# A change to a kernel

A Trainium2 kernel in raw Bass. Each change is traced through the code before it is run; then its result is given, and at the end why.

## The inputs

From the reference program:

~~~python
kernel_name = 'mk_perceiver_d2_seqx_r4_59ca26'
~~~

The reference program's inputs, by name, type and shape:

~~~text
x: float32 [4, 256, 256]
ctx_1024: float32 [4, 4096, 256]
mask_BxSxS2_ik1: int32 [4, 256, 4096]
L0_xattn_Wq: float32 [1024, 256]
L0_xattn_bq: float32 [1024]
L0_xattn_Wk: float32 [1024, 256]
L0_xattn_bk: float32 [1024]
L0_xattn_Wv: float32 [1024, 256]
L0_xattn_bv: float32 [1024]
L0_xattn_Wo: float32 [256, 1024]
L0_xattn_bo: float32 [256]
L0_attn_in_w: float32 [1024, 256]
L0_attn_conv_w: float32 [512, 1, 4]
L0_attn_conv_b: float32 [512]
L0_attn_xproj_w: float32 [48, 512]
L0_attn_dt_w: float32 [512, 16]
L0_attn_dt_b: float32 [512]
L0_attn_A_log: float32 [512, 16]
L0_attn_D: float32 [512]
L0_attn_out_w: float32 [256, 512]
L0_ffn_norm_gamma: float32 [256]
L0_ffn_slot_norm_gamma: float32 [256]
L0_ffn_slot_embeds: float32 [8, 128, 256]
L0_ffn_w1: float32 [8, 256, 1024]
L0_ffn_b1: float32 [8, 1024]
L0_ffn_w2: float32 [8, 1024, 256]
L0_ffn_b2: float32 [8, 256]
L1_xattn_Wq: float32 [256, 256]
L1_xattn_bq: float32 [256]
L1_xattn_Wk: float32 [256, 256]
L1_xattn_bk: float32 [256]
L1_xattn_Wv: float32 [256, 256]
L1_xattn_bv: float32 [256]
L1_xattn_Wo: float32 [256, 256]
L1_xattn_bo: float32 [256]
L1_attn_Wq: float32 [256, 256]
L1_attn_bq: float32 [256]
L1_attn_Wk: float32 [256, 256]
L1_attn_bk: float32 [256]
L1_attn_Wv: float32 [256, 256]
L1_attn_bv: float32 [256]
L1_attn_Wo: float32 [256, 256]
L1_attn_bo: float32 [256]
L1_ffn_w_gate: float32 [768, 256]
L1_ffn_w_up: float32 [768, 256]
L1_ffn_w_down: float32 [256, 768]
~~~

## The kernel

This version passes the check below. Parts that the changes do not touch are left out, as marked.

~~~python
from collections import namedtuple
from contextlib import ExitStack
import concourse.bass as bass
from concourse import mybir
F32 = mybir.dt.float32
F32R = mybir.dt.float32r
BF16 = mybir.dt.bfloat16
I32 = mybir.dt.int32
ALU = mybir.AluOpType
ACT = mybir.ActivationFunctionType
AX = mybir.AxisListType
P = 128
BANK = 512
B = 4
S = 256
D = 256
S2 = 4096
KD = D // P
QT = S // P
# ... lines 20 to 22 left out
XN_DH = 16
XN_HEADS = 4
XN_GROUPS = D // XN_DH // XN_HEADS
FFN_I = 768
# ... lines 27 to 35 left out
    def sb(self, name, shape, dt=F32, scope=None, side=None):
        return (scope or self.ctx).enter_context(self.nc.sbuf_tensor(name, shape, dt, side=side))
# ... lines 38 to 49 left out
    k.PS = k.ctx.enter_context(k.nc.psum_tensor("psum", [P, 8, BANK], F32))
    k.ident = k.sb("identity", [P, P])
# ... lines 52 to 54 left out
    k.Y = k.sb("y_normed", [P, NT, D])
    k.YT = k.sb("y_transposed", [P, KD, TOK])
# ... lines 57 to 71 left out
    for engine in (k.pe, k.act, k.dve, k.pool):
# ... lines 73 to 80 left out
        last = k.dve.bn_aggr(k.mv[:, t, :], k.stats[:, t, :])
# ... lines 82 to 100 left out
def yt_dve(k, n):
    for g in range(NT // 4):
        k.dve.wait_ge(k.ln.yt_pe, 4 * n + KD * g + 1)
        k.dve.tensor_copy(k.YT[:, 0, 4 * g * P:4 * (g + 1) * P], k.PS[:, KD * g, :]).then_inc(k.ln.yt_dve, 1)
def yt_act(k, n):
    for g in range(NT // 4):
        k.act.wait_ge(k.ln.yt_pe, 4 * n + KD * g + 2)
        k.act.copy(k.YT[:, 1, 4 * g * P:4 * (g + 1) * P], k.PS[:, KD * g + 1, :]).then_inc(k.ln.yt_act, 1)
# ... lines 109 to 114 left out
        last = k.pe.matmul(out, l, r, start=(n == 0), stop=(n == len(terms) - 1))
# ... lines 116 to 120 left out
    def sb(name, shape, dt=F32):
        return k.sb("xw_" + name, shape, dt, scope)
# ... lines 123 to 142 left out
    t["peaks"], t["sums"] = sb("chunk_peaks", [P, 2, CH]), sb("piece_sums", [P, 2, XW_PIECES])
# ... lines 144 to 151 left out
def wide_sp(k, t, s, ctxT_in, ctxN_in):
    sp, d = k.sp, k.dram
    def load_words(b, c):
        sp.dma_start(t["raw"](b, c), d["ctxT"][b].rearrange("(k p) s -> p k s", p=P)[
            :, :, c * BANK:(c + 1) * BANK]).then_inc(ctxT_in[c], 16)
# ... lines 157 to 202 left out
def wide_pe(k, t, s, ctxT_in, ctxN_in):
    pe, PS, HK = k.pe, k.PS, XW_HK
# ... lines 205 to 288 left out
    for i in range(NT):
# ... lines 290 to 304 left out
        pe.wait_ge(s.row, 1)
# ... lines 306 to 309 left out
def wide_act(k, t, s, ctxT_in, ctxN_in):
    act, PS, d = k.act, k.PS, k.dram
# ... lines 312 to 316 left out
    def exponentials(i, piece):
# ... lines 318 to 322 left out
        act.activation(part, part, ACT.Exp, bias=t["neg"][:, i:i + 1],
                       accum_out=t["sums"][:, i % 2, piece:piece + 1]).then_inc(s.exp, 1)
# ... lines 325 to 349 left out
    for i in range(NT):
        if i == 1:
            act.wait_ge(s.row, 1)
# ... lines 353 to 364 left out
def wide_dve(k, t, s, ctxT_in, ctxN_in):
    dve, PS, HK = k.dve, k.PS, XW_HK
# ... lines 367 to 372 left out
    def scores(i):
        dve.wait_ge(s.filled, i + 1)
        dve.wait_ge(s.mask, 16 * (i + 1))
        for c in range(CH):
# ... lines 377 to 380 left out
            dve.tensor_reduce(t["peaks"][:, i % 2, c:c + 1], t["E"][:, i % 2, cols], AX.X, ALU.max).then_inc(s.peak, 1)
    def row_peak(i):
        dve.wait_ge(s.peak, CH * (i + 1))
        dve.tensor_reduce(t["neg"][:, i:i + 1], t["peaks"][:, i % 2, :], AX.X, ALU.max, negate=True).then_inc(s.neg, 1)
    def reciprocal_sum(i):
        dve.wait_ge(s.exp, XW_PIECES * (i + 1))
        dve.tensor_reduce(t["total"][:, i:i + 1], t["sums"][:, i % 2, :], AX.X, ALU.add).then_inc(s.total, 1)
# ... lines 388 to 399 left out
    def added(i):
        dve.wait_ge(s.o_pe, i + 1)
        dve.wait_ge(s.plus, i + 1)
        dve.tensor_tensor(k.X[:, i, :], k.X[:, i, :], PS[:, 7, 0:D], ALU.add).then_inc(s.x, 1)
# ... lines 404 to 425 left out
        last = dve.tensor_scalar(t["bvB"][:, h, :], k.ones[:], t["bv"][:, h:h + 1], None, ALU.mult)
# ... lines 427 to 429 left out
    dve.tensor_reduce(t["dot"][:], t["biases"][:], AX.X, ALU.add).then_inc(s.bias_dot, 1)
# ... lines 431 to 448 left out
    dve.tensor_scalar(t["small"][:], PS[:, 5, 0:NT], t["beta"][:, 0:1], -XW_SCALE, ALU.add, ALU.mult).then_inc(s.small, 1)
    dve.wait_ge(s.small, 1)
    dve.tensor_scalar(t["fill"][:], t["small"][:], XW_MASKED, None, ALU.add).then_inc(s.small, 1)
    for i in range(NT):
# ... lines 453 to 461 left out
        dve.tensor_tensor(t["rowC"][:], PS[:, 5, 0:D], t["bo"][:], ALU.add).then_inc(s.row, 1)
# ... lines 463 to 465 left out
def wide_pool(k, t, s, ctxT_in, ctxN_in):
# ... lines 467 to 472 left out
    k.pool.wait_ge(s.row, 1)
    for i in range(NT):
        k.pool.tensor_tensor(k.X[:, i, :], k.X[:, i, :], t["rowC"][:], ALU.add).then_inc(s.plus, 1)
# ... lines 476 to 482 left out
        for engine in (wide_sp, wide_act, wide_pe, wide_dve, wide_pool):
# ... lines 484 to 494 left out
    def sb(name, shape, dt=F32):
        return k.sb("ctx_" + name, shape, dt, scope)
    t = {"bk": sb("bk", [P, KD]), "wk2": sb("wk_words", [P, 2, KD, D], F32R), "wv2": sb("wv_words", [P, 2, KD, D], F32R),
         "minus": sb("minus_identity", [P, P], F32R), "chunk": sb("raw_weights", [P, KD, BANK]),
# ... lines 499 to 503 left out
def context_sems(k):
    s = k.sems("ctx", "weights words in0 in1 vp vc vs kp0 kp1 kr0 kr1 ks0 ks1 v_ones")
# ... lines 506 to 510 left out
        self.step, self.at = step, 0
# ... lines 512 to 515 left out
def context_sp(k, t, sems):
# ... lines 517 to 521 left out
    def fetch(i):
        for a in range(2):
            sp.dma_start(t["loaded"][:, i % 2, a, :, :], k.ctx_words[i // CH, a].rearrange("(k p) s -> p k s", p=P)[
                :, :, i % CH * BANK:(i % CH + 1) * BANK]).then_inc((s.in0, s.in1)[i % 2], 16)
# ... lines 526 to 544 left out
def context_pool(k, t, sems):
    s, pool = sems[0], k.pool
    pool.memset(t["V"][:, :, :, :, XN_DH], 1.0).then_inc(s.v_ones, 1)
    pool.tensor_scalar(t["minus"][:], k.ident[:], -1.0, None, ALU.mult).then_inc(s.words, 1)
    pool.wait_ge(s.weights, 48)
    for n, (w, w2) in enumerate(((t["wk"], t["wk2"]), (t["wv"], t["wv2"]))):
        pool.tensor_copy(w2[:, 0, :, :], w).then_inc(s.words, 1)
        pool.wait_ge(s.words, 2 * n + 2)
        pool.tensor_tensor(w2[:, 1, :, :], w, w2[:, 0, :, :].bitcast(F32), ALU.subtract).then_inc(s.words, 1)
def context_pe(k, t, sems, bank, free):
    s, kp, kr, ks = sems
    pe, PS = k.pe, k.PS
    def keys(i, m):
        if i == 0:
            pe.wait_ge(s.words, 5)
        free("keys", i, m)
        wait_chunk(pe, s, i)
        products(k, PS[:, bank("keys", i, m), :], [[t["wk2"][:, a, kd, m * P:(m + 1) * P] for a in range(2)] for kd in range(KD)],
                 [[t["words"][:, i % 2, a, kd, :] for a in range(2)] for kd in range(KD)]).then_inc(kp[m], 1)
# ... lines 564 to 630 left out
MX_DI, MX_N, MX_RANK, MX_TAPS = 512, 16, 16, 4
MX_DT, MX_PAD = MX_DI // P, MX_TAPS - 1
MX_HALF = 2 * S
MX_NQ = 2
# ... lines 635 to 637 left out
MX_MUL, MX_ADD, MX_SUM = 1, 2, 4
# ... lines 639 to 664 left out
def mx_sums(new):
    late = new - MX_SUM - 1
# ... lines 667 to 671 left out
    at = 0
# ... lines 673 to 686 left out
    MX_USE.update((use, r) for r, use in enumerate(MX_ORDER))
# ... lines 688 to 699 left out
    def sb(name, shape, dt=F32):
        return k.sb("mx_" + name, shape, dt, scope)
# ... lines 702 to 725 left out
    for at in (0, MX_COPY):
# ... lines 727 to 757 left out
def mixer_pe(k, t, s, ct, cs):
    pe, PS, DT = k.pe, k.PS, MX_DT
# ... lines 760 to 792 left out
    def spread(half, q, first):
        for j in range(first, first + MX_NQ):
            r = 2 * MX_NQ * (half * MX_NU + q) + j
            row = MX_RANK + q * MX_NQ + j % MX_NQ + MX_N * (j // MX_NQ)
# ... lines 797 to 851 left out
    act, PS, DT, d = k.act, k.PS, MX_DT, k.dram
# ... lines 853 to 937 left out
def mixer_dve(k, t, s, ct, cs):
    dve, PS, DT = k.dve, k.PS, MX_DT
    norm_dve(k, 1)
    yt_dve(k, 1)
    dve.tensor_tensor(t["pick"][:], k.ident[:, 0:MX_COPY], k.ident[:, MX_COPY:], ALU.add).then_inc(s.word_lo, 1)
# ... lines 943 to 945 left out
    for m in range(DT):
        u = t["U"][:, m, :].rearrange("p (b s) -> p b s", b=B)
        dve.wait_ge(s.xc, 2 * m + 2)
        dve.tensor_scalar(u, t["xpad"][:, m % 2, :, 0:S], t["conv_w"][:, m, 0:1], t["conv_b"][:, m:m + 1],
                          ALU.mult, ALU.add).then_inc(s.tap, 1)
        for j in range(1, MX_TAPS):
            dve.wait_ge(s.tap, MX_TAPS * m + j)
            dve.scalar_tensor_tensor(u, t["xpad"][:, m % 2, :, j:j + S], t["conv_w"][:, m, j:j + 1], u,
                                     ALU.mult, ALU.add).then_inc(s.tap, 1)
    def words(half):
# ... lines 956 to 975 left out
    def recur(i):
# ... lines 977 to 979 left out
        dve.tensor_tensor_scan(flat, t["decay"][i % MX_DECAYS].rearrange("p n t -> p (n t)"), flat, 0.0,
                               ALU.mult, ALU.add).then_inc(s.scan, 1)
# ... lines 982 to 988 left out
    def added(i):
        h = t["state"][:, i % MX_STATES, :, :]
        dve.wait_ge(s.cmul, i + 1)
        dve.tensor_tensor(h[:, 0, :], h[:, 0, :], h[:, 1, :], ALU.add).then_inc(s.cadd, 1)
    def gated(i):
# ... lines 994 to 998 left out
        dve.scalar_tensor_tensor(t["U"][:, m, tokens], t["U"][:, m, tokens], t["skip"][:, m:m + 1],
                                 PS[:, MX_Y, :], ALU.mult, ALU.add).then_inc(s.y, 1)
# ... lines 1001 to 1015 left out
    for tile in range(NT):
        dve.wait_ge(s.out, tile + 1)
        dve.tensor_tensor(k.X[:, tile, :], k.X[:, tile, :], PS[:, tile % 2, 0:D], ALU.add).then_inc(s.x, 1)
# ... lines 1019 to 1025 left out
        for engine in (mixer_sp, mixer_pool, mixer_act, mixer_pe, mixer_dve):
# ... lines 1027 to 1043 left out
    def sb(name, shape, dt=F32):
        return k.sb("moe_" + name, shape, dt, scope)
# ... lines 1046 to 1102 left out
def moe_pe(k, t, s):
    pe, PS = k.pe, k.PS
# ... lines 1105 to 1174 left out
    transposed(k.Y, NT, 4)
# ... lines 1176 to 1198 left out
def moe_act(k, t, s):
    act, PS, d = k.act, k.PS, k.dram
# ... lines 1201 to 1212 left out
    def fill_weights(e):
# ... lines 1214 to 1216 left out
        for b in range(B):
            cols = slice(b * S, (b + 1) * S)
# ... lines 1219 to 1231 left out
    for kind, tiles in enumerate((t["slots"], k.Y)):
# ... lines 1233 to 1241 left out
    for kind, dst in enumerate((t["slotsT"], k.YT)):
# ... lines 1243 to 1265 left out
def moe_dve(k, t, s):
    dve, PS = k.dve, k.PS
    def logits():
        return PS[:, 0:2, :].rearrange("p a n -> p (a n)")
    def fill_weights(e):
# ... lines 1271 to 1276 left out
        for b in range(B):
            f = t["fill"][:, e % 2, b * S:(b + 1) * S]
# ... lines 1279 to 1291 left out
    def shifted(e):
        if e == 0:
            dve.wait_ge(s.lpe, ME_E + 1)
        dve.tensor_tensor(t["mixT"][:, e, :], t["mixT"][:, e, :], logits(), ALU.add).then_inc(s.mix, 1)
# ... lines 1296 to 1325 left out
    def output(e, b):
# ... lines 1327 to 1329 left out
        dve.tensor_tensor(t["EO"][:, e, b, 0:D], PS[:, 6 + use % 2, 0:D], t["b2"][:], ALU.add).then_inc(s.go, 1)
# ... lines 1331 to 1339 left out
    for kind, (tiles, weight) in enumerate(((t["slots"], t["slot_gamma"]), (k.Y, t["gamma"]))):
# ... lines 1341 to 1343 left out
    for kind, dst in enumerate((t["slotsT"], k.YT)):
# ... lines 1345 to 1374 left out
def soft_moe(k, clear, late):
    with ExitStack() as scope:
# ... lines 1377 to 1380 left out
        narrow_early(k, late, s)
    k.nc.all_engine_barrier()
XN_PAIRS = XN_HEADS // 2 * XN_GROUPS
XN_W = 32
XN_KT = S2 // P
XN_STEPS = XN_KT // 2
XN_VW = XN_DH + 1
XN_VPAD = XN_W - XN_VW
XN_SPREAD = P // (D // XN_DH)
XN_HALF = P // 2
XN_SHIFT = 2 * XN_DH
XN_LOW = XN_SHIFT + 2
XN_ROWS = XN_LOW + XN_DH
XN_KEY_ROWS = ((0, 0), (XN_DH, 1), (XN_LOW, 0))
XN_QUERY_ROWS = ((0, 0), (XN_DH, 0), (XN_LOW, 1))
XN_SCALE = XN_DH ** -0.5
XN_N = B * XN_PAIRS
XN_TOP = CH * QT
XN_LEAD = 6
XN_KSLOTS, XN_KHALVES = 4, 2
# ... lines 1401 to 1406 left out
def narrow_before(n, step):
# ... lines 1408 to 1412 left out
    if n > XN_PAIRS and n % XN_PAIRS == 1 and step == 7:
        uses.append(("projected", n // XN_PAIRS - 1))
    if step == 14 and n + 1 < XN_N:
        uses.append(("shift", n + 1))
    return uses
XN_FIRST = [("normed", 0), ("query", 0), ("normed", 1), ("normed", 2), ("query", 1), ("shift", 0), ("query", 2), ("row", 0)]
XN_END = XN_W * (P // XN_W - 1)
XN_CHOSEN = 2
def narrow_numbers():
    uses = list(XN_FIRST)
    for n in range(XN_N):
        for step in range(XN_STEPS):
            uses += narrow_before(n, step) + [("exp", n, step, a) for a in range(2)]
    XN_USE.update((use, r) for r, use in enumerate(uses))
narrow_numbers()
# ... lines 1428 to 1433 stand in the diff
    return XN_PAIRS - (b == B - 1)
def narrow_parts(b):
    return (0, P), (1, P if b < B - 1 else XN_END)
def narrow_rows(a, first=0, last=XN_ROWS):
    return slice(a * XN_HALF + first, a * XN_HALF + last)
def narrow_load_keys(k, there, tile, n, half):
    b, pair = n // XN_PAIRS, n % XN_PAIRS
    cols = slice(half * S2 // XN_KHALVES, (half + 1) * S2 // XN_KHALVES)
    k.sp.wait_ge(k.ctx_sems[3][2 * pair // XN_PAIRS], 32 * CH * (b + 1))
    for a in range(2):
        head = slice((2 * pair + a) * XN_DH, (2 * pair + a + 1) * XN_DH)
        for at, word in XN_KEY_ROWS:
            k.sp.dma_start(tile[narrow_rows(a, at, at + XN_DH), cols], k.K_words[word, b, head, cols]).then_inc(there, 16)
def narrow_early(k, scope, s):
    k.xn_keys = k.sb("xn_k_words", [P, S2], F32, scope, "right")
    k.xn_keys_in = k.sem_row("xn_keys0_", XN_KHALVES)
    for there in (s.w1h, s.w1l, s.w2h, s.w2l):
        k.sp.wait_ge(there, ME_E)
    for half in range(XN_KHALVES):
        narrow_load_keys(k, k.xn_keys_in[half], k.xn_keys, 0, half)
def narrow_tiles(k, scope):
    def sb(name, shape, dt=F32):
        return k.sb("xn_" + name, shape, dt, scope)
# ... lines 1457 to 1478 stand in the diff
    sp, d = k.sp, k.dram
    vs = k.ctx_sems[0].vs
    Rd = k.nc.dram_tensor("rsum_rows", (B, D // XN_DH, S), F32, kind="Internal").ap()
    Qd = k.nc.dram_tensor("q_rows", (2, B, D, S), F32, kind="Internal").ap()
    def load_keys(n, half):
        narrow_load_keys(k, keys[n % XN_KSLOTS][half], t["K"][n % XN_KSLOTS], n, half)
    def store_queries(b):
        for word in range(2):
            if word:
# ... lines 1488 to 1492 left out
    def load_queries(b):
        sp.wait_ge(s.q_out, 32 * (b + 1))
        if b >= 2:
            sp.wait_ge(s.made, XN_USE["exp", XN_PAIRS * (b - 1) - 1, XN_STEPS - 1, 1] + 1)
        for at, word in XN_QUERY_ROWS:
            for a in range(2):
                sp.dma_start(t["Q"][narrow_rows(a, at, at + XN_DH), b % 2, :, :].bitcast(F32),
                             Qd[word, b].rearrange("(r a i) s -> a i r s", a=2, i=XN_DH)[a]).then_inc(s.q_in, 16)
    def load_values(n):
        sp.wait_ge(vs, 16 * CH * (n // XN_PAIRS + 1))
        sp.dma_start(t["V"][:, n % 2, 0:XN_KT * 2 * XN_VW].rearrange("p (c n) -> p c n", c=CH), k.V_all[n // XN_PAIRS, :, :, n % XN_PAIRS, :].rearrange(
            "c p n -> p c n")).then_inc(values[n % 2], 16)
    def head_rows(n):
        b, pair = n // XN_PAIRS, n % XN_PAIRS
# ... lines 1507 to 1512 left out
        for a in range(2):
            head = 2 * pair + a
            c, first = head * XN_DH // P, head * XN_DH % P
            for half in range(2):
                at = XN_W * (2 * half + a)
                sp.dma_start(t["O"][first:first + XN_DH, c, half, :], t["sums"][at:at + XN_DH, n % 2, :]
                             ).then_inc(s.o_in, 16)
                sp.dma_start(t["den"][head * XN_SPREAD:(head + 1) * XN_SPREAD, half, :],
                             t["sums"][at + XN_DH:at + XN_VW, n % 2, :].rearrange("o (e s) -> o e s", e=XN_SPREAD)
                             ).then_inc(s.den_in, 16)
    def spread_inverses(b):
        there = 2 * narrow_moved(b)
        sp.wait_ge(s.den, 2 * (b + 1))
        sp.dma_start(Rd[b, 0:there].rearrange("h (e s) -> (h e) s", e=XN_SPREAD), t["den"][0:there * XN_SPREAD, 0, :]
                     ).then_inc(s.r_out, 16)
        sp.wait_ge(s.r_out, 16 * (b + 1))
        for c in range(KD):
            heads = Rd[b, c * P // XN_DH:min((c + 1) * P // XN_DH, there)]
            n = heads.shape[0]
            sp.dma_start(t["rsum"][0:n * XN_DH, c, :], heads[:, None, :].to_broadcast([n, XN_DH, S])).then_inc(s.r_in, 16)
    for tile in t["K"]:
        for a in range(2):
            rows = narrow_rows(a, XN_SHIFT, XN_LOW)
            sp.dma_start(tile[rows, :].rearrange("p (c n) -> p c n", n=P),
                         k.ones[rows, None, :].to_broadcast([XN_LOW - XN_SHIFT, S2 // P, P])).then_inc(s.k_ones, 16)
# ... lines 1538 to 1546 left out
    for n in range(1, XN_KSLOTS):
# ... lines 1548 to 1557 left out
    for n in range(XN_N):
        if n < XN_N - 1:
            head_rows(n)
        if n + 2 < XN_N:
            sp.wait_ge(s.sum, XN_STEPS * (n + 1))
# ... lines 1563 to 1565 left out
        if n == XN_PAIRS or n == 2 * XN_PAIRS:
            load_queries(n // XN_PAIRS + 1)
        if n + XN_KSLOTS < XN_N:
            sp.wait_ge(s.made, XN_USE["exp", n, XN_STEPS - 1, 1] + 1)
            load_keys(n + XN_KSLOTS, 0)
            load_keys(n + XN_KSLOTS, 1)
        if n % XN_PAIRS == narrow_moved(n // XN_PAIRS) - 1:
            spread_inverses(n // XN_PAIRS)
def narrow_pool(k, t, sems):
# ... lines 1575 to 1578 left out
        if b:
            pool.wait_ge(s.q_out, 32 * b)
        pool.tensor_tensor(t["qw"][:, 1, :, :], t["qx"][:], t["qw"][:, 0, :, :].bitcast(F32), ALU.subtract
                           ).then_inc(s.qlo, 1)
    def zeros(b):
        if b >= 2:
            pool.wait_ge(s.made, XN_USE["exp", XN_PAIRS * (b - 1) - 1, XN_STEPS - 1, 1] + 1)
        for a in range(2):
            rows = narrow_rows(a, XN_SHIFT, XN_LOW)
# ... lines 1588 to 1593 stand in the diff
            pool.wait_ge(s.made, XN_USE["shift", m - 1] + 1)
        neg = t["neg"][:, m % 2, :].rearrange("p (q a) -> p q a", a=2)
        pool.tensor_copy(t["neg_words"][:, :, :, XN_SHIFT], neg).then_inc(s.words, 1)
        pool.wait_ge(s.words, 2 * m + 1)
        pool.tensor_tensor(t["neg_words"][:, :, :, XN_SHIFT + 1], neg, t["neg_words"][:, :, :, XN_SHIFT].bitcast(F32),
                           ALU.subtract).then_inc(s.words, 1)
    def halves(b):
        pool.wait_ge(s.o_in, 64 * (XN_PAIRS * b + narrow_moved(b)))
        if b:
            pool.wait_ge(s.made, XN_USE["projected", b - 1] + 1)
        if b < B - 1:
            pool.tensor_tensor(t["OT"], t["O"][:, :, 0, :], t["O"][:, :, 1, :], ALU.add).then_inc(s.halves, 1)
            return
        for c, rows in narrow_parts(b):
            last = pool.tensor_tensor(t["OT"][0:rows, c, :], t["O"][0:rows, c, 0, :], t["O"][0:rows, c, 1, :], ALU.add)
        last.then_inc(s.halves, 1)
    def choice():
        ident = k.ident[:].rearrange("p (h a w) -> p h a w", h=2, a=2)
        pool.tensor_tensor(t["choice"][:, 0, :, :], ident[:, 0, :, 0:XN_DH], ident[:, 1, :, 0:XN_DH], ALU.add
                           ).then_inc(s.choice, 1)
        ones = [ident[:, h, :, XN_DH:XN_VW].to_broadcast([P, 2, XN_DH]) for h in range(2)]
        pool.tensor_tensor(t["choice"][:, 1, :, :], ones[0], ones[1], ALU.add).then_inc(s.choice, 1)
# ... lines 1616 to 1620 left out
    zeros(0)
    zeros(1)
    query(0)
    pool.wait_ge(s.weights, 48)
    for c in range(KD):
        last = pool.tensor_scalar(t["bvB"][:, c, :], k.ones[:], t["bv"][:, c:c + 1], None, ALU.mult)
    last.then_inc(s.wide, 1)
    query(1)
    words(0)
    query(2)
    choice()
    for n in range(XN_N):
        if n == XN_QUERY_3:
            query(B - 1)
        if n % XN_PAIRS == 1 and 0 < n // XN_PAIRS < B - 1:
            pool.wait_ge(s.words, 2 * (n + 1))
            pool.wait_ge(s.plus, min(n - 1, NT))
            zeros(n // XN_PAIRS + 1)
        if n and n % XN_PAIRS == 0:
            halves(n // XN_PAIRS - 1)
# ... lines 1641 to 1648 stand in the diff
            pool.tensor_tensor(k.X[:, n - 1, :], k.X[:, n - 1, :], t["row"][:], ALU.add).then_inc(s.plus, 1)
        if n == CA_FOLD_BIASES:
            pool.wait_ge(k.ca_in, CA_LOADS)
            for c in range(KD):
                pool.tensor_scalar(t["bvB"][:, c, :], k.ones[:], k.ca_weights["bv"][:, c:c + 1], None, ALU.mult)
            pool.tensor_tensor(k.ca_weights["bqk"][:], k.ca_weights["bq"][:], k.ca_weights["bk"][:], ALU.mult
                               ).then_inc(k.cf.biases, 1)
    halves(B - 1)
def narrow_pe(k, t, sems):
    s, keys, values = sems
    pe, PS, W = k.pe, k.PS, XN_W
    K, Q = [tile[:].bitcast(F32R) for tile in t["K"]], t["Q"]
# ... lines 1661 to 1668 left out
        last = pe.matmul(PS[:, narrow_mix_bank(i), 0:D + 1], k.moe_mixT[:, e, i * P:(i + 1) * P],
                         k.moe_out[:, e, i // QT, :], start=(e == 0), stop=(e == ME_E - 1))
# ... lines 1671 to 1675 left out
    def normed(b):
        free("normed", b)
        pe.wait_ge(s.y, QT * (b + 1))
        for c in range(KD):
            for q in range(QT):
                at = (c * QT + q) * P
                last = pe.transpose(PS[:, narrow_bank("normed", b), at:at + P], k.Y[:, b * QT + q, c * P:(c + 1) * P],
                                    k.ident[:])
        last.then_inc(s.made, 1)
    def query(b):
# ... lines 1686 to 1689 left out
        for c in range(KD):
            for kd in range(KD):
                last = pe.matmul(PS[:, narrow_bank("query", b), c * S:(c + 1) * S], t["wq"][:, kd, c * P:(c + 1) * P],
                                 k.YT[:, kd, b * S:(b + 1) * S], start=(kd == 0), stop=(kd == KD - 1))
        last.then_inc(s.made, 1)
    def row_constant(_):
        free("row", 0)
        pe.wait_ge(s.wide, 1)
        pe.wait_ge(s.weights, 48)
        for c in range(KD):
            last = pe.matmul(PS[:, narrow_bank("row", 0), 0:D], t["bvB"][:, c, :], t["wo"][:, c, :], start=(c == 0),
                             stop=(c == KD - 1))
        last.then_inc(s.made, 1)
    def shift_rows(m):
        free("shift", m)
        pe.wait_ge(s.words, 2 * (m + 1))
        for q in range(QT):
            last = pe.matmul(PS[:, narrow_bank("shift", m), q * P:(q + 1) * P],
                             t["neg_words"][:, q, :, :].rearrange("p a r -> p (a r)"), t["ident"][:], start=True, stop=True)
# ... lines 1709 to 1712 left out
        for q in range(QT):
            for c in range(KD):
                last = pe.matmul(PS[:, narrow_bank("projected", b), q * D:(q + 1) * D], t["OT"][:, c, q * P:(q + 1) * P],
                                 t["wo"][:, c, :], start=(c == 0), stop=(c == KD - 1))
        last.then_inc(s.made, 1)
    between = {"normed": normed, "query": query, "row": row_constant, "shift": shift_rows, "projected": projected}
    def maxima_ready(x):
        m, i = x // XN_TOP, x % XN_TOP
        if x >= 2:
# ... lines 1722 to 1727 stand in the diff
            pe.wait_ge(s.q_in, 96 * (m // XN_PAIRS + 1))
        if i % (XN_TOP // XN_KHALVES) == 0:
# ... lines 1730 to 1737 stand in the diff
                         K[n % XN_KSLOTS][narrow_rows(a), kt * P:(kt + 1) * P],
                         Q[narrow_rows(a), n // XN_PAIRS % 2, n % XN_PAIRS, :], start=True, stop=True)
    def slots(n, step):
        x = XN_STEPS * n + step + XN_TOP + XN_LEAD
        more = x < XN_N * XN_TOP
        if step == 0:
            pe.wait_ge(s.taken, XN_USE["shift", n] + 1)
        for a in range(2):
# ... lines 1746 to 1749 left out
            if more:
                maxima(x, 1 - a).then_inc(s.top, 1)
            exponentials(n, step, a, 1).then_inc(s.made, 1)
    def weighted(n, step):
# ... lines 1754 to 1761 left out
        for half in range(2):
            for a in range(2):
                at = (2 * (2 * step + half) + a) * XN_VW
                j = 2 * half + a
                last = pe.matmul(PS[W * j:W * (j + 1), XN_ACC, 0:S], t["V"][:, n % 2, at:at + W],
                                 t["weights"][:, step % 4, a, half, :], start=(step == 0), stop=(step == XN_STEPS - 1),
# ... lines 1768 to 1775 left out
    pe.wait_ge(s.ident, 1)
    for x in range(XN_TOP + XN_LEAD):
# ... lines 1778 to 1781 left out
        if x == XN_TOP + XN_LEAD - 2:
            shift_rows(0)
        maxima_ready(x)
        for a in range(2):
            maxima(x, a).then_inc(s.top, 1)
# ... lines 1787 to 1791 left out
    for n in range(XN_N):
        for step in range(XN_STEPS):
# ... lines 1794 to 1796 left out
            if n == XN_N - 1 and step in CA_FOLD_STEPS:
                causal_fold_pe(k, CA_FOLD_STEPS.index(step), t["bvB"], s.top_read, XN_N * XN_TOP)
            if step >= 2:
                weighted(n, step - 2)
            elif n:
                weighted(n - 1, XN_STEPS + step - 2)
    def last_projected(c):
        if c == 0:
            pe.wait_ge(s.o, B)
        for q in range(QT):
            if c:
                pe.wait_ge(s.last_o, q + 1)
            last = pe.matmul(PS[:, q, 0:D], t["OT"][:, c, q * P:(q + 1) * P], t["wo"][:, c, :], start=(c == 0),
                             stop=(c == KD - 1))
            if c:
                last.then_inc(s.last_pe, 1)
    def chosen():
        pe.wait_ge(s.choice, 2)
        pe.wait_ge(k.cf.folded, CA_FOLDED)
        pe.wait_ge(s.acc, XN_N)
        for i in range(2):
            last = pe.matmul(PS[XN_END:, XN_CHOSEN, i * S:(i + 1) * S], t["choice"][:, i, :, :].rearrange("p a n -> p (a n)"),
                             t["sums"][:, (XN_N - 1) % 2, :], start=True, stop=True)
        last.then_inc(s.chosen, 1)
    for step in (XN_STEPS - 2, XN_STEPS - 1):
        weighted(XN_N - 1, step)
    pe.wait_ge(s.top_read, XN_N * XN_TOP)
    chosen()
# ... lines 1825 to 1829 left out
def narrow_act(k, t, sems):
    s, keys, values = sems
    act, PS = k.act, k.PS
# ... lines 1833 to 1839 left out
    def normed(b):
        act.copy(k.YT[:, :, b * S:(b + 1) * S], made("normed", b).rearrange("p (c s) -> p c s", c=KD)).then_inc(s.taken, 1)
    def query(b):
# ... lines 1843 to 1846 left out
        for c in range(KD):
            act.activation(t["qw"][:, 0, c, :], bank[:, c * S:(c + 1) * S], ACT.Identity, bias=t["bq"][:, c:c + 1])
        for c in range(KD):
            last = act.activation(t["qx"][:, c, :], bank[:, c * S:(c + 1) * S], ACT.Identity, bias=t["bq"][:, c:c + 1])
        last.then_inc(s.taken, 1)
    def row_constant(_):
        act.copy(t["row"][:], made("row", 0)[:, 0:D]).then_inc(s.taken, 1)
    def shift_rows(m):
        bank = made("shift", m)
        for a in range(2):
            rows = narrow_rows(a, XN_SHIFT, XN_LOW)
            last = act.copy(t["Q"][rows, m // XN_PAIRS % 2, m % XN_PAIRS, :], bank[rows, 0:S])
        last.then_inc(s.taken, 1)
    def projected(b):
        bank = made("projected", b)
        if b:
            act.wait_ge(s.x, b)
        act.copy(t["proj"].rearrange("p q d -> p (q d)"), bank).then_inc(s.taken, 1)
    between = {"normed": normed, "query": query, "row": row_constant, "shift": shift_rows, "projected": projected}
    def exponentials(n, step, a):
        at = XN_STEPS * n + step
        bank = made("exp", n, step, a)
        if a == 0 and at >= 4:
# ... lines 1870 to 1875 stand in the diff
            act.wait_ge(s.o_in, 64 * (n - 1))
            act.wait_ge(s.den_in, 64 * (n - 1))
        act.copy(t["sums"][:, n % 2, :], PS[:, XN_ACC, 0:S]).then_inc(s.acc, 1)
    root(0)
    act.copy(t["ident"][:], k.ident[:]).then_inc(s.ident, 1)
    normed(0)
    act.wait_ge(s.wq, 32)
    query(0)
    root(1)
    normed(1)
    root(2)
    normed(2)
    query(1)
    shift_rows(0)
    root(3)
    query(2)
    row_constant(0)
    for n in range(XN_N):
        for step in range(XN_STEPS):
            for kind, which in narrow_before(n, step):
# ... lines 1896 to 1901 stand in the diff
    act.activation(k.loaded[:, 0:1], k.zero[:], ACT.Sqrt)
    ffn_turned_act(k, 0)
def narrow_dve(k, t, sems):
    s, keys, values = sems
    dve, PS = k.dve, k.PS
# ... lines 1907 to 1912 stand in the diff
        dve.wait_ge(s.top_read, XN_TOP * (m + 1))
        if m >= 2:
            dve.wait_ge(s.words, 2 * (m - 1))
        dve.tensor_reduce(t["neg"][:, m % 2, :], t["peaks"][:, m % 2, :, :, :].rearrange("p q a c -> p (q a) c"), AX.X,
                          ALU.max, negate=True).then_inc(s.neg, 1)
    def inverted(b):
        den = t["den"][0:2 * narrow_moved(b) * XN_SPREAD, :, :]
        dve.wait_ge(s.den_in, 64 * (XN_PAIRS * b + narrow_moved(b)))
        dve.tensor_tensor(den[:, 0, :], den[:, 0, :], den[:, 1, :], ALU.add).then_inc(s.den, 1)
        dve.wait_ge(s.den, 2 * b + 1)
        dve.reciprocal(den[:, 0, :], den[:, 0, :]).then_inc(s.den, 1)
    def normalised(b):
        dve.wait_ge(s.r_in, 32 * (b + 1))
        dve.wait_ge(s.halves, b + 1)
        if b < B - 1:
            dve.tensor_tensor(t["OT"], t["OT"], t["rsum"][:], ALU.mult).then_inc(s.o, 1)
            return
        for c, rows in narrow_parts(b):
            last = dve.tensor_tensor(t["OT"][0:rows, c, :], t["OT"][0:rows, c, :], t["rsum"][0:rows, c, :], ALU.mult)
        last.then_inc(s.o, 1)
    def projected(b):
# ... lines 1934 to 1936 left out
        dve.tensor_tensor(x, x, t["proj"], ALU.add).then_inc(s.x, 1)
# ... lines 1938 to 1940 left out
    def mixed(i):
# ... lines 1942 to 1944 left out
        dve.scalar_tensor_tensor(k.X[:, i, :], PS[:, narrow_mix_bank(i), 0:D], k.moe_mix_r[:, i:i + 1],
                                 k.X[:, i, :], ALU.mult, ALU.add).then_inc(s.mixed, 1)
        dve.wait_ge(s.mixed, i + 1)
        dve.bn_stats(k.stats[:, i, :], k.X[:, i, :]).then_inc(s.stats, 1)
    def normed(b):
# ... lines 1950 to 1957 left out
        for i in tiles:
            dve.tensor_scalar(k.Y[:, i, :], k.X[:, i, :], k.mv[:, i, 0:1], k.rstd[:, i:i + 1], ALU.subtract,
# ... lines 1960 to 1969 left out
    for x in range(XN_N * XN_TOP):
# ... lines 1971 to 1975 left out
        if x % XN_TOP == XN_TOP - 1:
            shift(x // XN_TOP)
        n, step = (x - XN_TOP - XN_LEAD) // XN_STEPS, (x - XN_TOP - XN_LEAD) % XN_STEPS
        if n > 0 and n % XN_PAIRS == 0 and step == 11:
            inverted(n // XN_PAIRS - 1)
        if n > XN_PAIRS and n % XN_PAIRS == 1 and step == 3:
            normalised(n // XN_PAIRS - 1)
        if n > XN_PAIRS and n % XN_PAIRS == 1 and step == 10:
            projected(n // XN_PAIRS - 1)
# ... lines 1985 to 1991 left out
    inverse = t["rsum"][XN_END:, KD - 1, :]
    dve.wait_ge(s.chosen, 1)
    for q in range(QT):
        cols = slice(q * P, (q + 1) * P)
        dve.reciprocal(inverse[:, cols], PS[XN_END:, XN_CHOSEN, S + q * P:S + (q + 1) * P]).then_inc(s.last_den, 1)
        dve.wait_ge(s.last_den, q + 1)
        dve.tensor_tensor(t["OT"][XN_END:, KD - 1, cols], PS[XN_END:, XN_CHOSEN, cols], inverse[:, cols],
                          ALU.mult).then_inc(s.last_o, 1)
    dve.wait_ge(s.plus, NT)
    for q in range(QT):
        i = (B - 1) * QT + q
        dve.wait_ge(s.last_pe, q + 1)
        dve.tensor_tensor(k.X[:, i, :], k.X[:, i, :], PS[:, q, 0:D], ALU.add).then_inc(s.x, 1)
# ... lines 2005 to 2011 left out
        for engine in (narrow_sp, narrow_pool, narrow_pe, narrow_act, narrow_dve):
# ... lines 2013 to 2017 left out
FFN_W_SIZE = FFN_I * D // P
def place_ffn_weights(k):
    room, late = k.moe_out[:].rearrange("p e b d -> p (e b d)"), k.moe_mixT[:].rearrange("p e s -> p (e s)")
    parts = [room[:, i * FFN_W_SIZE:(i + 1) * FFN_W_SIZE] for i in range(5)]
# ... lines 2022 to 2024 left out
    k.ffn_downT = late[:, XN_LATE:XN_LATE + FFN_W_SIZE].rearrange("p (k n) -> p k n", n=D)
    steps = room[:, 5 * FFN_W_SIZE:5 * FFN_W_SIZE + 6 * FFN_BLOCKS].rearrange("p (a n b) -> p a n b", a=2, n=3)
# ... lines 2027 to 2034 left out
    dve, flat, step, inverse = k.dve, k.ffn_flat[n], k.ffn_steps[0][:, n, :], k.ffn_steps[1][:, n, :]
    blocks = flat.rearrange("p (a c) -> p a c", c=FFN_BLOCK)
    dve.wait_ge(k.fw_load[n], 16)
    dve.tensor_reduce(step, blocks, AX.X, ALU.max, apply_absolute_value=True).then_inc(k.fw.peak, 1)
# ... lines 2039 to 2042 left out
def ffn_rounded_dve(k, n):
    dve, flat, step, inverse = k.dve, k.ffn_flat[n], k.ffn_steps[0][:, n, :], k.ffn_steps[1][:, n, :]
# ... lines 2045 to 2049 left out
    dve.tensor_scalar(flat, flat, FFN_ROUND, None, ALU.add).then_inc(k.fw.raised, 1)
# ... lines 2051 to 2057 left out
def ffn_turned_pe(k, n):
    w = k.ffn_weights[n]
    for i in range(FFN_TURNS):
# ... lines 2061 to 2063 left out
        for j in range(FFN_TURN_ROWS):
            last = k.pe.transpose(k.PS[:, FFN_TURN_BANK + i, j * P:(j + 1) * P], w[:, r0 + j, c * P:(c + 1) * P], k.ident[:])
# ... lines 2066 to 2073 left out
CA_HIDDEN = -3.0e38
# ... lines 2075 to 2087 left out
def causal_early(k, scope):
    def sb(name, shape):
        return k.sb("ca_" + name, shape, F32, scope, "right")
    k.ca_weights = {n: sb(n, [P, KD, D + (n == "wv")]) for n in ("wq", "wk", "wv", "wo")}
    k.ca_weights.update({n: sb(n, [P, KD]) for n in ("bq", "bk", "bv", "bqk", "cq")})
    k.ca_weights.update({"row": sb("row", [P, D]), "both": sb("both_biases", [P, 1])})
    k.ca_in = k.semaphore("ca_weights")
    k.cf = k.sems("caf", "biases pe folded")
def causal_early_sp(k):
# ... lines 2097 to 2102 left out
    k.sp.dma_start(k.ca_weights["row"][:], k.dram["L1_attn_bo"].rearrange("(a d) -> a d", a=1).partition_broadcast(P)
                   ).then_inc(k.ca_in, 16)
def causal_fold_pe(k, part, bvB, top_read, tops):
    pe, PS, w = k.pe, k.PS, k.ca_weights
    if part == 0:
        pe.wait_ge(top_read, tops)
# ... lines 2109 to 2114 left out
        for i, (left, right) in enumerate((("wq", "bk"), ("wk", "bq"))):
# ... lines 2116 to 2131 left out
def causal_fold_dve(k):
    dve, PS, w = k.dve, k.PS, k.ca_weights
# ... lines 2134 to 2136 left out
    dve.tensor_tensor(w["row"][:], w["row"][:], PS[:, 1, 0:D], ALU.add).then_inc(k.cf.folded, 1)
    dve.tensor_scalar(w["wv"][:, :, D], PS[:, 3, 0:KD], CA_SCALE, None, ALU.mult).then_inc(k.cf.folded, 1)
    dve.tensor_scalar(w["cq"][:], PS[:, 3, KD:2 * KD], CA_SCALE, None, ALU.mult).then_inc(k.cf.folded, 1)
    dve.tensor_scalar(w["both"][:], PS[:, 3, 2 * KD:2 * KD + 1], CA_SCALE, None, ALU.mult).then_inc(k.cf.folded, 1)
def causal_tiles(k, scope):
    def sb(name, shape, dt=F32):
        return k.sb("ca_" + name, shape, dt, scope)
    return {"G": k.ca_weights["wq"], "H": k.ca_weights["wv"], "cq": k.ca_weights["cq"], "row": k.ca_weights["row"],
            "both": k.ca_weights["both"], "causal": sb("causal", [P, 2 * P]), "q": sb("q", [P, KD, TOK]),
            "V": sb("v", [P, NT, D + 1]), "A": sb("weights", [P, NT, S]), "AT": sb("weights_transposed", [P, NT, S]),
            "neg": sb("neg_max", [P, NT]), "total": sb("sum", [P, NT]), "rsum": sb("rsum", [P, NT])}
def causal_sems(k):
    return k.sems("ca", "cleared mask q_pe q v_pe v score_pe masked neg exp rsum at_pe at o_pe plus x")
def causal_pool(k, t, s):
# ... lines 2151 to 2156 left out
    k.pool.tensor_scalar(t["causal"][:], t["causal"][:], t["both"][:, 0:1], None, ALU.add).then_inc(s.mask, 1)
    for i in range(NT):
        k.pool.wait_ge(k.ln.y, 3 * NT + i + 1)
        k.pool.tensor_tensor(k.X[:, i, :], k.X[:, i, :], t["row"][:], ALU.add).then_inc(s.plus, 1)
def causal_pe(k, t, s):
    pe, PS = k.pe, k.PS
    def queries(half):
        for c in range(KD):
# ... lines 2165 to 2170 left out
            for kd in range(KD):
                last = pe.matmul(PS[:, ca_query_bank(half, c), :], t["G"][:, kd, c * P:(c + 1) * P],
                                 k.YT[:, kd, half * BANK:(half + 1) * BANK], start=(kd == 0), stop=(kd == KD - 1))
            last.then_inc(s.q_pe, 1)
    def values(i):
# ... lines 2176 to 2181 left out
        for kd in range(KD):
            last = pe.matmul(PS[:, ca_bank(CA_V, i), 0:D + 1], k.YT[:, kd, i * P:(i + 1) * P], t["H"][:, kd, :],
# ... lines 2184 to 2186 left out
        keys, at = ca_keys(i), (i - i % QT) * P
# ... lines 2188 to 2237 left out
    act, PS = k.act, k.PS
# ... lines 2239 to 2268 left out
def causal_dve(k, t, s):
    dve, PS = k.dve, k.PS
    def masked(i):
# ... lines 2272 to 2274 left out
        dve.scalar_tensor_tensor(t["A"][:, i, 0:keys], PS[:, ca_bank(CA_S, i), 0:keys], t["V"][:, i, D:D + 1],
                                 t["causal"][:, 2 * P - keys:], ALU.add, ALU.add).then_inc(s.masked, 1)
# ... lines 2277 to 2282 left out
    def inverted(half):
        tiles = slice(half * CA_HT, (half + 1) * CA_HT)
        dve.wait_ge(s.exp, CA_HT * (half + 1))
        dve.reciprocal(t["rsum"][:, tiles], t["total"][:, tiles]).then_inc(s.rsum, 1)
    def outputs(i):
        dve.wait_ge(s.o_pe, i + 1)
        dve.wait_ge(s.plus, i + 1)
        dve.wait_ge(s.rsum, i // CA_HT + 1)
        dve.scalar_tensor_tensor(k.X[:, i, :], PS[:, ca_bank(CA_O, i), 0:D], t["rsum"][:, i:i + 1], k.X[:, i, :], ALU.mult,
                                 ALU.add).then_inc(s.x, 1)
# ... lines 2293 to 2318 left out
        for engine in (causal_pool, causal_pe, causal_act, causal_dve):
# ... lines 2320 to 2331 left out
    def sb(name, shape, dt=F32):
        return k.sb("ml_" + name, shape, dt, scope)
# ... lines 2334 to 2338 left out
def mlp_sems(k):
    return k.sems("ml", "round down_pe down gate_pe gate up_pe up peak_y peak_gate peak_up peak_act peak_out top diagonal "
# ... lines 2341 to 2343 left out
    pe, PS = k.pe, k.PS
# ... lines 2345 to 2400 left out
    act, PS = k.act, k.PS
# ... lines 2402 to 2443 left out
def mlp_dve(k, t, s):
    dve, PS = k.dve, k.PS
# ... lines 2446 to 2448 left out
    def scale_of(n, parts, there, of=None):
        dve.wait_ge(there, parts)
        dve.tensor_reduce(t["top"][:, n:n + 1], peak[:, n, 0:parts], AX.X, ALU.max).then_inc(s.top, 1)
        dve.wait_ge(s.top, n + 1)
        if n:
            dve.wait_ge(s.most_pe, n)
        dve.tensor_scalar(t["diagonal"][:], k.ident[:], t["top"][:, n:n + 1], None, ALU.mult).then_inc(s.diagonal, 1)
# ... lines 2456 to 2530 left out
    for i in range(NT):
        dve.wait_ge(s.out, i + 1)
        dve.scalar_tensor_tensor(k.X[:, i, :], PS[:, i, 0:D], scales[:, 4, 0:1], k.X[:, i, :], ALU.mult,
                                 ALU.add).then_inc(s.x, 1)
# ... lines 2535 to 2538 left out
        for engine in (mlp_pe, mlp_act, mlp_dve):
# ... lines 2540 to 2593 left out
~~~

## The check

Each version is built for the chip and then run in the instruction-level simulator with its race detector on. The run must end, and the outputs must be finite and agree with the reference within bounds. A version can fail by a data race, a semaphore race, a deadlock, NaN or inf, wrong values, a read of memory that it has not written, or a refusal by the build. The simulator fills memory that was never written with NaN and refuses most reads of bytes that still belong to an earlier tile.

## Change 1, to the kernel above

~~~diff
--- before.py
+++ after.py
@@ -1428,6 +1428,12 @@
 def narrow_bank(*use):
     return XN_EXP_BANK + XN_USE[use] % XN_EXP_BANKS
 XN_LATE = 24 * S
+XN_LIFT_EVERY, XN_LIFT_AT, XN_LIFTS = 4, 2, 2
+XN_LOWEST = -3.0e38
+def narrow_lifted(x):
+    return x >= XN_TOP + XN_LEAD and x // XN_TOP % XN_PAIRS >= 2 and x % XN_LIFT_EVERY == XN_LIFT_AT
+XN_LIFTED = [x for x in range(XN_N * XN_TOP) if narrow_lifted(x)]
+XN_LIFT_OF = {x: i for i, x in enumerate(XN_LIFTED)}
 def narrow_mix_bank(i):
     return 3 if i in (1, 3, 5) else XN_ACC
 def narrow_moved(b):
@@ -1457,22 +1463,23 @@
     t = {"wq": sb("wq", [P, KD, D]), "bq": sb("bq", [P, KD]), "wo": sb("wo", [P, KD, D]),
          "bo": sb("bo", [P, D]), "bv": sb("bv", [P, KD]), "bvB": sb("bv_all_columns", [P, KD, P]),
          "row": sb("row_constant", [P, D]), "qx": sb("q_whole", [P, KD, S]), "qw": sb("q_words", [P, 2, KD, S], F32R),
-         "Q": sb("q_stack", [P, 2, XN_PAIRS, S], F32R),
+         "Q": sb("q_stack", [P, 2, XN_PAIRS, S], F32R), "minus": sb("q_minus", [P, XN_PAIRS, P], F32R),
          "K": [k.xn_keys] + [sb(f"k_words{i}", [P, S2]) for i in range(1, XN_KSLOTS)], "V": sb("v", [P, 2, XN_KT * 2 * XN_VW + XN_VPAD]),
          "peaks": sb("peaks", [P, 2, QT, 2, CH]),
          "neg": sb("neg_max", [P, 2, QT * 2]), "neg_words": sb("neg_words", [P, QT, 2, XN_HALF], F32R),
-         "choice": sb("choice", [P, 2, 2, XN_DH]), "ident": sb("identity_words", [P, P], F32R), "sums": sb("sums", [P, 2, S]),
-         "den": sb("denominators", [P, 2, S // XN_SPREAD]), "rsum": sb("rsum_by_channels", [P, KD, S])}
+         "choice": sb("choice", [P, 2, 2, XN_DH]), "ident": sb("identity_words", [P, P], F32R), "den": sb("denominators", [P, 2, S // XN_SPREAD]), "rsum": k.Y[:, 0:KD, :]}
+    t["lift"] = k.YT[:, :, 0:2 * S].rearrange("p i (a s) -> p i a s", a=2)
     late = k.moe_mixT[:].rearrange("p e s -> p (e s)")
     t["weights"] = late[:, 0:16 * S].rearrange("p (i a t s) -> p i a t s", i=4, a=2, t=2)
     t["O"] = late[:, 16 * S:20 * S].rearrange("p (c i s) -> p c i s", c=KD, i=2)
     t["OT"] = late[:, 20 * S:22 * S].rearrange("p (c s) -> p c s", c=KD)
+    t["sums"] = late[:, XN_LATE + FFN_W_SIZE:XN_LATE + FFN_W_SIZE + 2 * S].rearrange("p (i s) -> p i s", i=2)
     t["proj"] = late[:, 22 * S:24 * S].rearrange("p (q d) -> p q d", q=QT)
     return t
 def narrow_sems(k):
     s = k.sems("xn", "mix_pe mix_r mixed stats aggr root rstd y wq k_ones weights pads zeros made taken qlo q_out q_in top top_read "
                      "neg words sum acc o_in den_in r_out r_in halves den ident o wide row plus x "
-                     "choice chosen last_den last_o last_pe")
+                     "choice chosen last_den last_o last_pe minus lift")
     return s, [k.xn_keys_in] + [k.sem_row(f"xn_keys{slot}_", XN_KHALVES) for slot in range(1, XN_KSLOTS)], k.sem_row("xn_values", 2)
 def narrow_sp(k, t, sems):
     s, keys, values = sems
@@ -1588,6 +1595,17 @@
             pool.tensor_copy(t["Q"][rows, b % 2, :, :].rearrange("p r s -> p (r s)"),
                              k.zero[rows, 0:1].to_broadcast([XN_LOW - XN_SHIFT, XN_PAIRS * S])).then_inc(s.zeros, 1)
             pool.wait_ge(s.zeros, 2 * b + a + 1)
+    def minus(b, earlier, done):
+        pool.wait_ge(earlier, done)
+        pool.wait_ge(s.q_in, 96 * (b + 1))
+        pool.wait_ge(s.zeros, 2 * (b + 1))
+        if b:
+            pool.wait_ge(s.top, 2 * XN_TOP * XN_PAIRS * b)
+        for a in range(2):
+            rows = narrow_rows(a)
+            pool.tensor_scalar(t["minus"][rows, :, :], t["Q"][rows, b % 2, :, 0:P].bitcast(F32), -1.0, None, ALU.mult
+                               ).then_inc(s.minus, 1)
+            pool.wait_ge(s.minus, 2 * b + a + 1)
     def words(m):
         pool.wait_ge(s.neg, m + 1)
         if m:
@@ -1641,8 +1659,11 @@
         if n == 0:
             pool.wait_ge(s.taken, XN_USE["row", 0] + 1)
             pool.tensor_tensor(t["row"][:], t["row"][:], t["bo"][:], ALU.add).then_inc(s.row, 1)
+            minus(0, s.row, 1)
         if n + 1 < XN_N:
             words(n + 1)
+        if n % XN_PAIRS == XN_PAIRS - 2 and n // XN_PAIRS < B - 1:
+            minus(n // XN_PAIRS + 1, s.words, 2 * (n + 2))
         if 1 <= n <= NT:
             pool.wait_ge(s.row, 1)
             pool.wait_ge(s.y, n)
@@ -1722,6 +1743,8 @@
             pe.wait_ge(s.top_read, x - 1)
         elif x == 1:
             pe.wait_ge(s.mixed, XN_MIX_TILES)
+        if i == 0 and m % XN_PAIRS == 2:
+            pe.wait_ge(s.minus, 2 * (m // XN_PAIRS + 1))
         if i == 0 and m % XN_PAIRS == 0:
             pe.wait_ge(s.zeros, 2 * (m // XN_PAIRS + 1))
             pe.wait_ge(s.k_ones, 16 * 2 * XN_KSLOTS)
@@ -1730,8 +1753,14 @@
             pe.wait_ge(keys[m % XN_KSLOTS][i * XN_KHALVES // XN_TOP], 96 * (m // XN_KSLOTS + 1))
     def maxima(x, a):
         m, c, q = x // XN_TOP, x % XN_TOP // QT, x % QT
-        return pe.matmul(PS[:, 2 * (x % 2) + a, :], Q[narrow_rows(a), m // XN_PAIRS % 2, m % XN_PAIRS, q * P:(q + 1) * P],
-                         K[m % XN_KSLOTS][narrow_rows(a), c * BANK:(c + 1) * BANK], start=True, stop=True)
+        queries = Q[narrow_rows(a), m // XN_PAIRS % 2, m % XN_PAIRS, q * P:(q + 1) * P]
+        keys_of = K[m % XN_KSLOTS][narrow_rows(a), c * BANK:(c + 1) * BANK]
+        if not narrow_lifted(x):
+            return pe.matmul(PS[:, 2 * (x % 2) + a, :], queries, keys_of, start=True, stop=True)
+        negated = t["minus"][narrow_rows(a), m % XN_PAIRS, :]
+        pe.matmul(PS[:, 2 * (x % 2) + a, 0:S], queries, keys_of[:, 0:S], start=True, stop=True)
+        pe.matmul(PS[:, 2 * (x % 2) + a, S:], queries, keys_of[:, S:], start=True, stop=False)
+        return pe.matmul(PS[:, 2 * (x % 2) + a, S:], negated, keys_of[:, 0:S], start=False, stop=True)
     def exponentials(n, step, a, half):
         kt = 2 * step + half
         return pe.matmul(PS[:, narrow_bank("exp", n, step, a), half * S:(half + 1) * S],
@@ -1870,6 +1899,12 @@
             act.wait_ge(s.sum, at - 3)
         act.activation(t["weights"][:, step % 4, a, :, :], bank.rearrange("p (t s) -> p t s", t=2), ACT.Exp,
                        scale=XN_SCALE).then_inc(s.taken, 1)
+    def lifted(x):
+        i = XN_LIFT_OF[x]
+        act.wait_ge(s.top, 2 * (x + 1))
+        if i >= XN_LIFTS:
+            act.wait_ge(s.top_read, XN_LIFTED[i - XN_LIFTS] + 1)
+        act.activation(t["lift"][:, i % XN_LIFTS, :, :], PS[:, 2 * (x % 2):2 * (x % 2) + 2, S:], ACT.Relu).then_inc(s.lift, 1)
     def accumulated(n):
         act.wait_ge(s.sum, XN_STEPS * (n + 1))
         if n >= 2:
@@ -1896,6 +1931,8 @@
                 between[kind](which)
             for a in range(2):
                 exponentials(n, step, a)
+            if XN_STEPS * n + step + XN_TOP + XN_LEAD in XN_LIFT_OF:
+                lifted(XN_STEPS * n + step + XN_TOP + XN_LEAD)
             if step == 1 and n:
                 accumulated(n - 1)
     accumulated(XN_N - 1)
@@ -1907,6 +1944,15 @@
     def maxima(x):
         m, c, q = x // XN_TOP, x % XN_TOP // QT, x % QT
         dve.wait_ge(s.top, 2 * (x + 1))
+        if narrow_lifted(x):
+            i = XN_LIFT_OF[x]
+            dve.wait_ge(s.lift, i + 1)
+            for a in range(2):
+                last = dve.tensor_tensor_reduce(t["lift"][:, i % XN_LIFTS, a, :], PS[:, 2 * (x % 2) + a, 0:S],
+                                                t["lift"][:, i % XN_LIFTS, a, :], 1.0, XN_LOWEST, ALU.add, ALU.max,
+                                                t["peaks"][:, m % 2, q, a, c:c + 1])
+            last.then_inc(s.top_read, 1)
+            return
         dve.tensor_reduce(t["peaks"][:, m % 2, q, :, c], PS[:, 2 * (x % 2):2 * (x % 2) + 2, :], AX.X, ALU.max
                           ).then_inc(s.top_read, 1)
     def shift(m):
~~~

### Trace

1. The diff in order.
- Constants: `XN_LIFT_EVERY, XN_LIFT_AT, XN_LIFTS` = 4, 2, 2, a floor of -3.0e38, and the set of lifted x.
- Tiles: `minus` is new; `rsum` becomes a view of `k.Y[:, 0:KD, :]`, `lift` a view of `k.YT`, `sums` a view of `late`.
- Semaphores `minus` and `lift` are new.
- Pool: `minus(b, earlier, done)`, called at n = 0, 6, 14, 22.
- PE: a wait on `s.minus`, and three matmuls per head for a lifted x in the maxima banks 0 to 3.
- ACT: `lifted(x)`, a Relu from PSUM to `lift`.
- DVE: `tensor_tensor_reduce` into `peaks`.

2. Which x are lifted? CH = 4096/512 = 8, so XN_TOP = 16. XN_PAIRS = 2·4 = 8, XN_N = 32 and XN_STEPS = 16. The first is x = 34 (m = 2, i = 2). Every lifted x is even, so q = x % 2 = 0. That decides whether `minus`, which holds only query columns `0:P`, suffices: it does, since q = 1 is never lifted. The last is x = 510, issued at n = 30, step 8. ACT's test `16n + step + 22 in XN_LIFT_OF` reaches 34 at n = 0, step 12, and 510 at n = 30, step 8. Every lifted x therefore gets its Relu.

3. Arithmetic: columns 0:S hold a = q·k1. Columns S: receive q·k2, then -q·k1. ACT takes relu(b - a), and DVE adds a and takes the maximum, giving max(a, b). Each `c:c+1` peak is written for both heads. Rounding only moves the softmax shift slightly.

4. PSUM bits: the second matmul has `start=True` in the same bank as the first. Does it destroy the first half? The Trainium skill's PSUM page says that this flag clears bits, not data, over the 2 KiB bank. The first half is not accumulated again. The third matmul, `start=False`, finds the bits of columns S: set by the second, and adds. All three writes for head a use the same row group, so a bank does not see two row tiles from this change.

5. Rows XN_SHIFT to XN_LOW: a nonzero shift in `minus` would spoil b - a, since K holds ones there. `minus(0)` runs after words(0), so pair 0 of Q may already hold a shift; lifted x uses only pairs 2 to 7. Could ACT write pair 1 while Pool reads Q? shift_rows(1) on PE waits `s.words` 4, which words(1) produces after Pool's `pool.wait_ge(s.minus, ...)`. The write for pair 0 precedes the `taken` count of "row" 0, which Pool waited for. At n = 6, `minus(1)` comes before words(8), hence before any shift into slot 1. The rows are zero where they are used.

6. Who fills Q for Pool? `q_in` 96·(b+1) covers six DMAs per batch, and `zeros` 2·(b+1) covers the two zero rows. Could a later batch's DMAs meet the 96 early at `minus(0)`? words(0) waited `s.neg` 1, which lies behind PE's own wait of 96 at m = 0, so the first batch is already complete. `load_queries(2)` waits for exp of n = 7, far behind PE's `s.minus` wait at m = 2; slot 0 is therefore not overwritten under Pool's read.

7. Rewriting `minus`: for b = 1 Pool waits `s.top` 256, which is every matmul through x = 127. words(7) has already waited `s.neg` 8, which needs x = 127, so the wait cannot stall. PE asks for `s.minus` 4 at m = 10, x = 160, slot n = 8, step 10. Pool needs only words(7) and data of batch 1 before that. For b = 3 at n = 22, zeros(3) was issued at n = 17 and the load is issued by SP at n = 16. No cycle appears.

8. The lift loop: ACT at x waits `top` 2(x+1), raised within the PE slot whose exponentials ACT has just taken. DVE then waits `lift` i+1. PE's x+2 waits `top_read` x+1, so banks are not rewritten before both readers finish. Can ACT be stuck before lifted(x) on a later DVE result? Shift n+1 at step 14 needs DVE through x = 16n+31, while the previous slot already released x = 16n+35. projected waits `s.x` for the previous batch, long past. The `top_read` wait for `XN_LIFTED[i-2]` concerns an x at least 8 earlier. DVE and ACT never read one bank together, because DVE waits for `lift`.

9. View `lift`: `k.YT[:, :, 0:2 * S]` is [P, 2, 512], split into two slots of [2, 256]. Its bytes belonged to batches 0 and 1, read by query(0) and query(1). ACT's own query(1) consumed their products before the loop. normed(2) and later batches use columns from 512. Each lift, the first at n = 0 step 12, writes its slot before DVE reads it.

10. View `rsum`: Y tiles 0 and 1 are 256 wide, equal to S. PE's normed(0) read them in the prologue. The first DMA into them follows `s.den`, after batch 0's heads, so it is ordered. Later normed batches touch tiles 2 and up. The final inverse writes rows XN_END on before reading them.

11. View `sums`: XN_LATE + FFN_W_SIZE = 6144 + 1536 = 7680, through 8191. `ffn_downT` ends at 7680 and `weights`, `O`, `OT`, `proj` end at 6144. `moe_mixT` is ME_E·1024 wide; `room` must hold over 7680 words at about 4·257 per expert, which points to eight experts, so it ends at 8192. ACT first writes at n = 1, step 1, all partitions; the mixing matmuls read all experts of `moe_mixT`, and `weights` overwrote other parts of it earlier still. Whatever else lines 2022 to 2034 place there is left out.

12. Space: `minus` adds 8·128·4 = 4096 bytes per partition; `sums` and `rsum` free 2048 each, so growth is zero. Operands: Pool's tile is SBUF, starting at partitions 0 and 64. DVE has one PSUM tensor input and one SBUF input, starting at the same partition, within the skill's rule of one PSUM input. The output over `lift` is the same addresses element by element. Relu is in every table set according to the ScalarE page.

13. Forecast: no fault follows from the printed lines. The riskiest new access is Pool's read of Q shift rows beside ACT's writes; `pool.wait_ge(s.minus, 2 * b + a + 1)` ahead of the next `words` closes it. Residual doubt rests on the fused reduce instruction and the omitted placements.

Verdict before the run: it passes the check (chance of passing: 77 in 100).

### Result

The version passed the check. It also gave the right result on a Trainium2 chip.

## Why change 1 passed

A near version failed with a data race:

~~~text
RaceCondition: Serialization hazard (Pool instruction with Q7 core 4 reading SBUF partitions 64-79 then Pool instruction with Q7 core 0 reading SBUF partitions 64-79): the earlier instruction is Pool instruction #155 and engine Pool is only synchronized with Pool instructions through #152 when the current instruction issues; two Q7 cores both reading, or both writing, the same 16 SBUF partitions at the same time can corrupt data and hang the Pool engine (seen on trn2 hardware). Make the Pool engine wait for the earlier instruction's completion before it issues the current one.
Earlier instruction:
[cut]
~~~

From that version to this one (the hunks that bear on the fault; 2 others are left out):

~~~diff
--- before.py
+++ after.py
@@ -1597,5 +1596,6 @@
                              k.zero[rows, 0:1].to_broadcast([XN_LOW - XN_SHIFT, XN_PAIRS * S])).then_inc(s.zeros, 1)
             pool.wait_ge(s.zeros, 2 * b + a + 1)
-    def minus(b):
+    def minus(b, earlier, done):
+        pool.wait_ge(earlier, done)
         pool.wait_ge(s.q_in, 96 * (b + 1))
         pool.wait_ge(s.zeros, 2 * (b + 1))
@@ -1606,4 +1606,5 @@
             pool.tensor_scalar(t["minus"][rows, :, :], t["Q"][rows, b % 2, :, 0:P].bitcast(F32), -1.0, None, ALU.mult
                                ).then_inc(s.minus, 1)
+            pool.wait_ge(s.minus, 2 * b + a + 1)
     def words(m):
         pool.wait_ge(s.neg, m + 1)
@@ -1650,8 +1651,4 @@
         if n == XN_QUERY_3:
             query(B - 1)
-        if n == 0:
-            minus(0)
-        if n % XN_PAIRS == XN_PAIRS - 2 and n // XN_PAIRS < B - 1:
-            minus(n // XN_PAIRS + 1)
         if n % XN_PAIRS == 1 and 0 < n // XN_PAIRS < B - 1:
             pool.wait_ge(s.words, 2 * (n + 1))
@@ -1663,6 +1660,9 @@
             pool.wait_ge(s.taken, XN_USE["row", 0] + 1)
             pool.tensor_tensor(t["row"][:], t["row"][:], t["bo"][:], ALU.add).then_inc(s.row, 1)
+            minus(0, s.row, 1)
         if n + 1 < XN_N:
             words(n + 1)
+        if n % XN_PAIRS == XN_PAIRS - 2 and n // XN_PAIRS < B - 1:
+            minus(n // XN_PAIRS + 1, s.words, 2 * (n + 2))
         if 1 <= n <= NT:
             pool.wait_ge(s.row, 1)
~~~

The rule comes from the message: two Q7 cores must not both read, or both write, the same 16 partitions at once. Cores count from each operand's start. In `minus`, the `a = 1` instruction starts at partition 64, so its core 0 reads 64-79, which core 4 reads in any full-partition Pool instruction starting at 0.

In the near version `minus(0)` stood first in the n = 0 trip and waited only on `s.q_in` and `s.zeros`; neither covers the full-partition instructions just before it. The message has core 4, then core 0, on 64-79, with Pool synchronized through #152 but not #155. The pair is likely an instruction of `choice()` followed by the `a = 1` half.

Here `minus(0, s.row, 1)` follows the row add, and `pool.wait_ge(earlier, done)` waits for its completion. Each core runs its own shares in order, so completion there covers the earlier ones. At n = 6, 14 and 22 the wait is `s.words` 2·(n + 2), the last increment of `words(n + 1)`.

The opposite order, the `a = 1` half and then a full-partition instruction such as the copy in `words(1)`, is closed by `pool.wait_ge(s.minus, 2 * b + a + 1)`. `zeros` in the passing kernel has the same form: a wait follows each half.

The trace in hindsight. The forecast was right, but no step tested the Q7 core overlap, the place where the near version broke. Step 12 noted starts "at partitions 0 and 64" and stopped there. Step 13 named `pool.wait_ge(s.minus, 2 * b + a + 1)` for the ordering against ACT's shift writes, never for core against core, and `pool.wait_ge(earlier, done)` was not examined. Step 11 rested on a guess of eight experts and on left-out placements; the pass settles that doubt for this run, as it does the doubt over the fused reduce.

To carry over. When a change adds Pool instructions starting at partition 64 among ones starting at 0, map the cores from each operand's start and check for a completion wait both before and after the added instruction.
